# A change to a kernel

A Trainium2 kernel in Tile for eight cores. Each change is traced through the code before it is run; then its result is given, and at the end why.

## The inputs

From the reference program:

~~~python
kernel_name = 'mk_xattn_ffn_d2_seqx_r8_87b434'
~~~

The reference program's inputs, by name, type and shape, before any split over the cores:

~~~text
x: bfloat16 [32, 64, 512]
ctx_4096: bfloat16 [32, 64, 512]
L0_xattn_Wq: bfloat16 [512, 4096]
L0_xattn_bq: bfloat16 [4096]
L0_xattn_Wkv: bfloat16 [512, 2048]
L0_xattn_bkv: bfloat16 [2048]
L0_xattn_Wo: bfloat16 [4096, 512]
L0_xattn_bo: bfloat16 [512]
L0_ffn_gate_w: bfloat16 [512, 8]
L0_ffn_up_w: bfloat16 [512, 1024]
L0_ffn_down_w: bfloat16 [1024, 512]
L0_ffn_fc1_w: bfloat16 [512, 256]
L0_ffn_fc2_w: bfloat16 [256, 512]
L0_ffn_expert_w: bfloat16 [256, 256]
L0_ffn_ln_gamma: bfloat16 [512]
L0_ffn_ln_beta: bfloat16 [512]
L1_xattn_wq: bfloat16 [512, 512]
L1_xattn_wk: bfloat16 [128, 512]
L1_xattn_wv: bfloat16 [128, 512]
L1_xattn_wo: bfloat16 [512, 512]
L1_xattn_ln_w: bfloat16 [512]
L1_ffn_W_gate: bfloat16 [512, 8]
L1_ffn_b_gate: bfloat16 [8]
L1_ffn_W_e: bfloat16 [8, 512, 512]
L1_ffn_b_e: bfloat16 [8, 512]
~~~

## The kernel

This version passes the check below.

~~~python
import numpy as np
from concourse import mybir
from concourse.libnrt import PhysicalAddress, get_dma_mask_from_physical, logical_to_physical_core_id
from concourse.kernels.custom_comms.operand import DstId, remote_transfer
BF = mybir.dt.bfloat16
H16 = mybir.dt.float16
F32 = mybir.dt.float32
ALU = mybir.AluOpType
ACT = mybir.ActivationFunctionType
AX = mybir.AxisListType
POOL = mybir.EngineType.Pool
CORES = ("core_a", "core_b", "hbm")
EPS = 1e-5
def input_shard_spec():
    return {"x": (CORES, None, None), "ctx_4096": (CORES, None, None)}
def _pa(arm, rank):
    lg = arm.logical - arm.logical % 8 + rank
    return PhysicalAddress.from_phys(logical_to_physical_core_id(lg % 128, arm.node_id_4, trn_type="TRN2"))
def _mask(arm, rank):
    return get_dma_mask_from_physical(_pa(arm, rank).phys, _pa(arm, 0).phys)
def kernel(tc, ins, outs):
    nc = tc.nc
    out = outs[0].rearrange("b s d -> (b s) d").rearrange("(c t p) d -> p c t d", t=2, p=128)
    with (
        tc.sbuf_pool(name="w", bufs=1) as W,
        tc.sbuf_pool(name="big", bufs=4) as BIG,
        tc.sbuf_pool(name="kv8p", bufs=2) as KV8,
        tc.sbuf_pool(name="wo8p", bufs=4) as WO8,
        tc.sbuf_pool(name="a", bufs=1) as A,
        tc.psum_pool(name="ps", bufs=1) as P,
    ):
        _kernel(tc, nc, ins, out, W, BIG, KV8, WO8, A, P)
def _kernel(tc, nc, ins, out, W, BIG, KV8, WO8, A, P):
    nbufs = {"ac0": 1, "ac1": 1, "m0": 1, "x": 1, "m1": 2, "t0": 1, "t1": 1}
    def pst(tag, shape=(128, 512), dt=F32):
        return P.tile(list(shape), dt, name=tag, bufs=nbufs[tag])
    xf = ins["x"].rearrange("b s d -> (b s) d").rearrange("(t p) d -> p t d", p=128)
    cf = ins["ctx_4096"].rearrange("b s d -> (b s) d").rearrange("(t p) d -> p t d", p=128)
    ctx = A.tile([128, 2, 512], BF, name="ctx", tag="prep")
    xb = [A.tile([128, 512], BF, name=f"xb{t}", tag=f"res{t}") for t in range(2)]
    smk = A.tile([128, 128], BF, name="smk")
    smq = A.tile([128, 128], BF, name="smq")
    ident = A.tile([128, 128], BF, name="ident")
    ident16 = A.tile([128, 128], H16, name="ident16")
    warm = A.tile([128, 512], BF, name="warm", tag="vd")
    nc.vector.memset(smk[:], 0.0)
    nc.vector.memset(smq[:], 0.0)
    nc.vector.memset(warm[:], 0.0)
    nc.gpsimd.memset(ident[:], 0.0)
    nc.gpsimd.affine_select(out=ident[:], in_=ident[:], compare_op=ALU.not_equal, fill=1.0, base=0,
                            pattern=[[-1, 128]], channel_multiplier=1)
    nc.vector.tensor_copy(out=ident16[:], in_=ident[:])
    wkv_d = ins["L0_xattn_Wkv"].rearrange("(k p) c -> p k c", p=128)
    Wk0 = KV8.tile([128, 4, 1024], BF, name="kv8")
    Wv0 = KV8.tile([128, 4, 1024], BF, name="kv8")
    with tc.manual_schedule(engines={mybir.EngineType.SP}):
        nc.sync.dma_start(out=ctx[:], in_=cf)
        for lo, hi in ((0, 256), (256, 512), (512, 1024)):
            nc.sync.dma_start(out=Wk0[:, :, lo:hi], in_=wkv_d[:, :, lo:hi])
            if lo == 0:
                nc.sync.dma_start(out=smk[0:16, :], in_=ins["L0_xattn_bkv"].rearrange("(h d) -> h d", d=128))
        for t in range(2):
            nc.sync.dma_start(out=xb[t][:], in_=xf[:, t])
        nc.sync.dma_start(out=smq[0:32, :], in_=ins["L0_xattn_bq"].rearrange("(h d) -> h d", d=128))
        nc.sync.dma_start(out=smq[32:36, :], in_=ins["L1_xattn_ln_w"].rearrange("(h d) -> h d", d=128))
        nc.sync.dma_start(out=Wv0[:], in_=wkv_d[:, :, 1024:2048])
    wq_d = ins["L0_xattn_Wq"].rearrange("(k p) c -> p k c", p=128)
    wo_d = ins["L0_xattn_Wo"].rearrange("(h p) c -> p h c", p=128)
    Wq, Wo = [None] * 4, [None] * 4
    def ld_q(i):
        Wq[i] = BIG.tile([128, 4, 1024], BF, name="big")
        nc.sync.dma_start(out=Wq[i][:], in_=wq_d[:, :, i * 1024:(i + 1) * 1024])
    def ld_o(i):
        Wo[i] = WO8.tile([128, 8, 512], BF, name="wo8")
        nc.sync.dma_start(out=Wo[i][:], in_=wo_d[:, i * 8:(i + 1) * 8, :])
    def load(name, key, kt, cols, pool=None):
        t = pool.tile([128, kt, cols], BF, name="kv8") if pool else W.tile([128, kt, cols], BF, name=name)
        nc.sync.dma_start(out=t[:], in_=ins[key].rearrange("(k p) c -> p k c", p=128))
        return t
    def load_bc(name, ap, cols):
        t = W.tile([128, cols], BF, name=name)
        nc.sync.dma_start(out=t[:], in_=ap[:].partition_broadcast(128))
        return t
    raw8 = W.tile([128, 8, 512], BF, name="raw8", tag="raw8")
    w1 = {}
    with tc.manual_schedule(engines={mybir.EngineType.SP}):
        ld_q(0)
        ld_q(1)
        ld_o(0)
        bo = load_bc("bo", ins["L0_xattn_bo"], 512)
        ld_q(2)
        for nm, rows in (("wk", 128), ("wv", 128), ("wo", 512), ("wq", 512)):
            if rows == 128:
                t = W.tile([128, 1, 512], BF, name="raw_" + nm)
            else:
                t = raw8[:, 4 * (nm == "wo"):4 * (nm == "wo") + 4]
            nc.sync.dma_start(out=t[:, :, :], in_=ins["L1_xattn_" + nm].rearrange("(t p) c -> p t c", p=128))
            w1[nm] = t
        ld_o(1)
        ld_q(3)
        ld_o(2)
        ld_o(3)
        gate0 = load("gate0", "L0_ffn_gate_w", 4, 8)
        fc1 = load("fc1", "L0_ffn_fc1_w", 4, 256)
        up = load("up", "L0_ffn_up_w", 4, 1024, KV8)
        exw = load("exw", "L0_ffn_expert_w", 2, 256)
        fc2 = load("fc2", "L0_ffn_fc2_w", 2, 512)
        gamma = load_bc("gamma", ins["L0_ffn_ln_gamma"], 512)
        beta = load_bc("beta", ins["L0_ffn_ln_beta"], 512)
        down = load("down", "L0_ffn_down_w", 8, 512, KV8)
        bgate = load_bc("bgate", ins["L1_ffn_b_gate"], 8)
        gate1 = load("gate1", "L1_ffn_W_gate", 4, 8)
        be = W.tile([128, 8, 512], BF, name="be", tag="raw8")
        nc.sync.dma_start(out=be[:], in_=ins["L1_ffn_b_e"][:].partition_broadcast(128))
        We = []
        we_d = ins["L1_ffn_W_e"].rearrange("e (k p) h -> p e k h", p=128)
        for e2 in range(4):
            wt = BIG.tile([128, 2, 4, 512], BF, name="big")
            for e in range(2):
                nc.sync.dma_start(out=wt[:, e], in_=we_d[:, e2 * 2 + e])
            We.append(wt)
    mhalf = A.tile([128, 1], F32, name="mhalf")
    nc.vector.memset(mhalf[:], -0.5)
    mq = A.tile([128, 8], BF, name="mq")
    nc.gpsimd.memset(mq[:], 1.0)
    nc.gpsimd.affine_select(out=mq[:], in_=mq[:], compare_op=ALU.is_ge, fill=0.0, base=0,
                            pattern=[[-16, 8]], channel_multiplier=1)
    nc.gpsimd.affine_select(out=mq[:], in_=mq[:], compare_op=ALU.is_ge, fill=0.0, base=15,
                            pattern=[[16, 8]], channel_multiplier=-1)
    onesbd = A.tile([128, 4, 8, 16], BF, name="onesbd")
    nc.gpsimd.memset(onesbd[:], 0.0)
    for j in range(4):
        nc.gpsimd.memset(onesbd[0:64, j, 2 * j, :], 1.0)
        nc.gpsimd.memset(onesbd[64:128, j, 2 * j + 1, :], 1.0)
    def rstd_of(pool, src, tag, a=1.0, b=EPS):
        st = pool.tile([128, 6], F32, name="st" + tag)
        mvv = pool.tile([128, 2], F32, name="mv" + tag)
        ve = pool.tile([128, 1], F32, name="ve" + tag)
        rs = pool.tile([128, 1], F32, name="rs" + tag)
        nc.vector.bn_stats(out=st[:], in_=src)
        nc.vector.bn_aggr(out=mvv[:], in_=st[:])
        nc.vector.tensor_scalar(out=ve[:], in0=mvv[:, 1:2], scalar1=a, scalar2=b, op0=ALU.mult, op1=ALU.add)
        nc.gpsimd.tensor_tensor(out=rs[:], in0=ve[:], in1=mhalf[:], op=ALU.pow)
        return mvv[:, 0:1], rs[:]
    def norm_x(pool, src, tag, a=1.0, b=EPS):
        m, rs = rstd_of(pool, src, tag, a, b)
        xn = pool.tile([128, 512], H16, name="xn" + tag)
        nc.vector.tensor_scalar(out=xn[:], in0=src, scalar1=m, scalar2=rs, op0=ALU.subtract, op1=ALU.mult)
        return xn
    def trans(tag, src, dst, ptag, eng=None):
        tp = pst(ptag, (128, 4, 128), H16)
        for k in range(4):
            nc.tensor.transpose(tp[:, k, :], src[:, k * 128:(k + 1) * 128], ident16[:])
        nc.vector.tensor_copy(out=dst, in_=tp[:])
    cT = A.tile([128, 4, 256], BF, name="cT")
    acc = [pst("ac0"), pst("ac1")]
    kbd = A.tile([128, 4, 8, 64], BF, name="kbd")
    vbd = A.tile([128, 4, 4, 8, 16], BF, name="vbd")
    wq1T = W.tile([128, 4, 4, 128], BF, name="wq1T")
    wo1T = W.tile([128, 4, 512], BF, name="wo1T")
    xres, oTs, box = [], {}, {}
    def wo(g, t):
        for h in range(g * 4, g * 4 + 4):
            nc.tensor.matmul(acc[t][:], lhsT=oTs[g, t][:, h % 4], rhs=Wo[h // 8][:, h % 8, :],
                             start=(h == 0), stop=(h == 31))
    with tc.sbuf_pool(name="h", bufs=1, reuse_waits="tile") as Hp:
        def ht(t, shape, dt, name, bufs=1):
            return Hp.tile(list(shape), dt, name=f"{name}_{t}", bufs=bufs)
        xnT = A.tile([128, 4, 256], H16, name="xnT")
        kT = A.tile([128, 8, 256], BF, name="kT")
        v = A.tile([128, 2, 1024], BF, name="v")
        ckv = A.tile([128, 16], F32, name="ckv")
        cq = A.tile([128, 36], F32, name="cq")
        with tc.manual_schedule(engines={mybir.EngineType.PE}):
            ps = pst("m1")
            for i in range(7):
                nc.tensor.matmul(ps[:], lhsT=warm[:, 0:128], rhs=warm[:], start=True, stop=True)
            for t in range(2):
                tp = pst("t%d" % t, (128, 4, 128), BF)
                for k in range(4):
                    nc.tensor.transpose(tp[:, k, :], ctx[:, t, k * 128:(k + 1) * 128], ident[:])
                if t == 0:
                    nc.scalar.copy(out=cT[:, :, t * 128:(t + 1) * 128], in_=tp[:])
                else:
                    nc.vector.tensor_copy(out=cT[:, :, t * 128:(t + 1) * 128], in_=tp[:])
            xn = [norm_x(Hp, xb[t][:], f"_{t}") for t in range(2)]
            for g2 in range(4):
                ps = pst("m0" if g2 % 2 else "x")
                for i in range(2):
                    g = g2 * 2 + i
                    for k in range(4):
                        nc.tensor.matmul(ps[:, i * 256:(i + 1) * 256], lhsT=Wk0[:, k, g * 128:(g + 1) * 128], rhs=cT[:, k, :],
                                         start=(k == 0), stop=(k == 3))
                if g2 == 0:
                    tp = pst("m1", (128, 128), BF)
                    nc.tensor.transpose(tp[:], smk[:], ident[:])
                    nc.vector.tensor_copy(out=ckv[:], in_=tp[:, 0:16])
                for i in range(2):
                    g = g2 * 2 + i
                    nc.scalar.activation(out=kT[:, g, :], in_=ps[:, i * 256:(i + 1) * 256], func=ACT.Identity,
                                         bias=ckv[:, g:g + 1])
            tp = pst("m1", (128, 128), BF)
            nc.tensor.transpose(tp[:], smq[:], ident[:])
            nc.vector.tensor_copy(out=cq[:], in_=tp[:, 0:36])
            for i in range(4):
                t, c = i // 2, i % 2
                ps = pst("m1")
                for k in range(4):
                    nc.tensor.matmul(ps[:], lhsT=cT[:, k, t * 128:(t + 1) * 128],
                                     rhs=Wv0[:, k, c * 512:(c + 1) * 512], start=(k == 0), stop=(k == 3))
                nc.vector.tensor_copy(out=v[:, t, c * 512:(c + 1) * 512], in_=ps[:])
                if i < 2:
                    trans("0", xn[i], xnT[:, :, i * 128:(i + 1) * 128], "t%d" % i)
        for t in range(2):
            xr = A.tile([128, 512], F32, name=f"S0{t}")
            nc.gpsimd.tensor_tensor(out=xr[:], in0=xb[t][:], in1=bo[:], op=ALU.add)
            xres.append(xr)
        sc0 = 1.0 / np.sqrt(128.0)
        pns = {}
        def att_q(g, t, qtag, stag, eng):
            qT = Hp.tile([128, 2, 4, 64], BF, name="qT", bufs=3)
            ps = pst(qtag, (128, 4, 128))
            for i in range(4):
                h = g * 4 + i
                for k in range(4):
                    nc.tensor.matmul(ps[:, i], lhsT=Wq[h // 8][:, k, (h % 8) * 128:(h % 8 + 1) * 128],
                                     rhs=xnT[:, k, t * 128:(t + 1) * 128], start=(k == 0), stop=(k == 3))
            if eng == "v":
                for b in range(2):
                    nc.vector.tensor_tensor(out=qT[:, b], in0=ps[:, :, b * 64:(b + 1) * 64],
                                            in1=cq[:, g * 4:g * 4 + 4].unsqueeze(2).broadcast_to([128, 4, 64]), op=ALU.add)
            else:
                for i in range(4):
                    nc.scalar.activation(out=qT[:, :, i, :], in_=ps[:, i].rearrange("p (b l) -> p b l", b=2), func=ACT.Identity,
                                         bias=cq[:, g * 4 + i:g * 4 + i + 1])
            ps = pst(stag, (128, 2, 2, 64))
            for hp in range(2):
                for b2 in range(2):
                    b = t * 2 + b2
                    nc.tensor.matmul(ps[:, hp, b2, :], lhsT=qT[:, b2, hp * 2:hp * 2 + 2, :],
                                     rhs=kT[:, g, b * 64:(b + 1) * 64], start=True, stop=True)
            ps = ps[:].rearrange("p b c k -> p (b c) k")
            mx = Hp.tile([128, 4], F32, name="mx", bufs=3)
            sm = Hp.tile([128, 4, 64], F32, name="sm", bufs=3)
            p = Hp.tile([128, 4, 64], H16, name="p", bufs=3)
            pn = Hp.tile([128, 4, 64], H16, name="pn", bufs=3)
            sums = Hp.tile([128, 4], F32, name="sums", bufs=3)
            rc = Hp.tile([128, 4], F32, name="rc", bufs=3)
            nc.vector.reduce_max(out=mx[:], in_=ps, axis=AX.X)
            nc.vector.tensor_tensor(out=sm[:], in0=ps, in1=mx[:].unsqueeze(2).broadcast_to([128, 4, 64]), op=ALU.subtract)
            nc.scalar.activation(out=p[:], in_=sm[:], func=ACT.Exp, scale=sc0)
            nc.vector.reduce_sum(out=sums[:], in_=p[:], axis=AX.X)
            nc.vector.reciprocal(out=rc[:], in_=sums[:])
            nc.gpsimd.tensor_tensor(out=pn[:], in0=p[:], in1=rc[:].unsqueeze(2).broadcast_to([128, 4, 64]), op=ALU.mult)
            pns[g, t] = pn
        def att_o(g, t, ttag):
            pn = pns.pop((g, t))
            tp = pst(ttag, (128, 2, 128), H16)
            for i in range(2):
                nc.tensor.transpose(tp[:, i, :], pn[:, 2 * i:2 * i + 2, :], ident16[:])
            pT = Hp.tile([128, 2, 128], H16, name="pT", bufs=3)
            nc.vector.tensor_copy(out=pT[:], in_=tp[:])
            oT = oTs[g, t] = Hp.tile([128, 4, 2, 64], BF, name=f"oT{t}", bufs=4)
            po = [pst("m1", (128, 4, 64)) for _ in range(2)]
            for b2 in range(2):
                nc.tensor.matmul(po[b2][:], lhsT=v[b2 * 64:(b2 + 1) * 64, t, g * 128:(g + 1) * 128],
                                 rhs=pT[b2 * 64:(b2 + 1) * 64], start=True, stop=True)
            for b2 in range(2):
                nc.scalar.activation(out=oT[:, :, b2, :], in_=po[b2][:], func=ACT.Identity, bias=ckv[:, 8 + g:9 + g])
        wkT = W.tile([128, 4, 128], BF, name="wkT")
        wvT = W.tile([128, 4, 128], BF, name="wvT")
        k1T = A.tile([128, 4, 64], BF, name="k1T")
        vd = A.tile([128, 4, 128], BF, name="vd", tag="vd")
        def prep_kv():
            cTd = box["cTd"] = A.tile([128, 4, 4, 2, 64], BF, name="cTd", tag="prep")
            for nm, dst in (("wk", wkT), ("wv", wvT)):
                tp = pst("t1", (128, 4, 128), BF)
                for k in range(4):
                    nc.tensor.transpose(tp[:, k, :], w1[nm][:, 0, k * 128:(k + 1) * 128], ident[:])
                nc.vector.tensor_copy(out=dst[:], in_=tp[:])
            for i in range(2):
                nc.gpsimd.tensor_copy(out=cTd[:, :, :, i, :], in_=cT[:].rearrange("p k (b l) -> p k b l", b=4))
        def prep_kv2():
            ps = pst("t1")
            for k in range(4):
                nc.tensor.matmul(ps[:, 0:256], lhsT=wkT[:, k, :], rhs=cT[:, k, :], start=(k == 0), stop=(k == 3))
            nc.vector.tensor_copy(out=k1T[:], in_=ps[:, 0:256].rearrange("p (b l) -> p b l", b=4))
            for b in range(4):
                nc.gpsimd.tensor_tensor(out=kbd[:, b], in0=k1T[:, b:b + 1, :].broadcast_to([128, 8, 64]),
                                        in1=mq[:].unsqueeze(2).broadcast_to([128, 8, 64]), op=ALU.mult)
        def prep_kv3():
            ps = pst("t1")
            for b in range(4):
                for k in range(4):
                    nc.tensor.matmul(ps[:, b * 128:(b + 1) * 128], lhsT=box["cTd"][:, k, b], rhs=wvT[:, k, :], start=(k == 0), stop=(k == 3))
            nc.vector.tensor_copy(out=vd[:].rearrange("p b c -> p (b c)"), in_=ps[:])
            for b in range(4):
                nc.gpsimd.tensor_tensor(out=vbd[:, b].rearrange("p j g d -> p j (g d)"),
                                        in0=vd[:, b:b + 1].broadcast_to([128, 4, 128]),
                                        in1=onesbd[:].rearrange("p j g d -> p j (g d)"), op=ALU.mult)
        def prep_q(t):
            tp = pst("t1", (128, 4, 128), BF)
            for k in range(4):
                nc.tensor.transpose(tp[:, k, :], w1["wq"][:, t, k * 128:(k + 1) * 128], ident[:])
            for k in range(4):
                nc.vector.tensor_scalar(
                    out=wq1T[:, k, :, t * 32:(t + 1) * 32].rearrange("p r (g d) -> p g r d", g=2),
                    in0=tp[:, k, :].rearrange("p (g r d) -> p g r d", g=2, r=4),
                    scalar1=cq[:, 32 + k:33 + k], scalar2=None, op0=ALU.mult)
        def prep_o(r):
            tp = pst("t1", (128, 4, 128), BF)
            for t in range(4):
                nc.tensor.transpose(tp[:, t, :], box["wop"][:, t, r, :], ident[:])
            nc.vector.tensor_copy(out=wo1T[:, r], in_=tp[:].rearrange("p t c -> p (t c)"))
        def prep_wop():
            wop = box["wop"] = A.tile([128, 4, 4, 128], BF, name="wop", tag="prep")
            for t in range(4):
                nc.gpsimd.tensor_copy(out=wop[:, t].rearrange("p r (g d) -> p r g d", g=8),
                                      in_=w1["wo"][:, t, :].rearrange("p (g r d) -> p r g d", g=8, r=4))
        def run(units, qtags, stag, ttag, eng, extra):
            n = len(units)
            for i in range(n + 2):
                if i < n:
                    att_q(*units[i], qtags[i % len(qtags)], stag, eng)
                if 1 <= i < n + 1:
                    att_o(*units[i - 1], ttag)
                for fn in extra.get(i, ()):
                    fn()
                if i >= 2:
                    wo(*units[i - 2])
        x1, x2, x3, nT1 = [None] * 2, [None] * 2, [None] * 2, [None] * 2
        def x1_of(t):
            x1[t] = A.tile([128, 512], F32, name=f"S1{t}")
            nc.vector.tensor_tensor(out=x1[t][:], in0=acc[t][:], in1=xres[t][:], op=ALU.add)
            xn = norm_x(Hp, x1[t][:], f"_{t}")
            nT1[t] = ht(t, (128, 4, 128), H16, "nT", 2)
            trans("", xn, nT1[t][:], f"t{t}")
        def ffn(t):
            nT = nT1[t]
            x1b = A.tile([128, 512], F32, name=f"S0{t}")
            nc.gpsimd.tensor_tensor(out=x1b[:], in0=x1[t][:], in1=beta[:], op=ALU.add)
            ps = pst(f"t{t}")
            for c in range(2):
                for k in range(4):
                    nc.tensor.matmul(ps[:, c * 128:(c + 1) * 128], lhsT=fc1[:, k, c * 128:(c + 1) * 128], rhs=nT[:, k, :],
                                     start=(k == 0), stop=(k == 3))
            for k in range(4):
                nc.tensor.matmul(ps[:, 256:264], lhsT=nT[:, k, :], rhs=gate0[:, k, :], start=(k == 0), stop=(k == 3))
            lat = ht(t, (128, 2, 128), BF, "lat")
            nc.vector.tensor_copy(out=lat[:].rearrange("p a b -> p (a b)"), in_=ps[:, 0:256])
            lg = ht(t, (128, 8), F32, "lg")
            nc.vector.tensor_copy(out=lg[:], in_=ps[:, 256:264])
            hT = ht(t, (128, 8, 128), BF, "hT")
            for half in range(2):
                ps = pst(f"ac{t}" if half else f"m{t}")
                for i in range(4):
                    c = half * 4 + i
                    for k in range(4):
                        nc.tensor.matmul(ps[:, i * 128:(i + 1) * 128], lhsT=up[:, k, c * 128:(c + 1) * 128], rhs=nT[:, k, :],
                                         start=(k == 0), stop=(k == 3))
                rl = ht(t, (128, 512), BF, "m1", 4)
                nc.scalar.activation(out=rl[:], in_=ps[:], func=ACT.Relu)
                nc.vector.tensor_tensor(out=hT[:, half * 4:half * 4 + 4, :].rearrange("p a b -> p (a b)"), in0=rl[:], in1=rl[:], op=ALU.mult)
                if half == 0:
                    ps = pst(f"t{t}")
                    for c in range(2):
                        for k in range(2):
                            nc.tensor.matmul(ps[:, c * 128:(c + 1) * 128], lhsT=exw[:, k, c * 128:(c + 1) * 128], rhs=lat[:, k, :],
                                             start=(k == 0), stop=(k == 1))
                    eo = ht(t, (128, 2, 128), BF, "eo")
                    nc.scalar.copy(out=eo[:].rearrange("p a b -> p (a b)"), in_=ps[:, 0:256])
            top = ht(t, (128, 8), F32, "top")
            nc.vector.max(out=top[:], in_=lg[:])
            rw = ht(t, (128, 1), F32, "rw")
            nc.vector.tensor_tensor(out=rw[:], in0=top[:, 0:1], in1=top[:, 1:2], op=ALU.add)
            ps = pst(f"t{t}")
            for k in range(2):
                nc.tensor.matmul(ps[:], lhsT=eo[:, k, :], rhs=fc2[:, k, :], start=(k == 0), stop=(k == 1))
            routed = ht(t, (128, 512), F32, "z", 3)
            nc.scalar.activation(out=routed[:], in_=ps[:], func=ACT.Copy, scale=rw[:])
            ps = pst(f"m{t}")
            for c in range(8):
                nc.tensor.matmul(ps[:], lhsT=hT[:, c, :], rhs=down[:, c, :], start=(c == 0), stop=(c == 7))
            f = ht(t, (128, 512), F32, "f")
            nc.vector.tensor_tensor(out=f[:], in0=ps[:], in1=routed[:], op=ALU.add)
            m, rs = rstd_of(Hp, f[:], f"_{t}")
            fg = ht(t, (128, 512), F32, "z", 3)
            nc.vector.scalar_tensor_tensor(out=fg[:], in0=f[:], scalar=m, in1=gamma[:], op0=ALU.subtract, op1=ALU.mult)
            x2[t] = A.tile([128, 512], F32, name=f"S1{t}")
            nc.vector.scalar_tensor_tensor(out=x2[t][:], in0=fg[:], scalar=rs, in1=x1b[:], op0=ALU.mult, op1=ALU.add)
        def attn1(t):
            xn = norm_x(Hp, x2[t][:], f"_{t}", a=1.0 + EPS, b=EPS * EPS)
            nT = ht(t, (128, 4, 128), H16, "nT", 2)
            trans("", xn, nT[:], f"t{t}")
            q1 = ht(t, (128, 2, 4, 64), BF, "q1")
            ps = pst(f"m{t}")
            for r in range(4):
                for k in range(4):
                    nc.tensor.matmul(ps[:, r * 128:(r + 1) * 128], lhsT=wq1T[:, k, r, :], rhs=nT[:, k, :], start=(k == 0), stop=(k == 3))
            nc.scalar.copy(out=q1[:].rearrange("p b r l -> p r b l"), in_=ps[:].rearrange("p (r b l) -> p r b l", r=4, b=2))
            oT1 = ht(t, (128, 4, 2, 64), BF, "oT1")
            for b2 in range(2):
                po = pst(f"ac{t}", (128, 2, 2, 2, 64))
                for rp in range(2):
                    ps = pst(f"m{t}", (128, 8, 64))
                    nc.tensor.matmul(ps[:], lhsT=q1[:, b2, rp * 2:rp * 2 + 2, :], rhs=kbd[:, 2 * t + b2], start=True, stop=True)
                    mx = ht(t, (128, 8), F32, "mx", 2)
                    sm = ht(t, (128, 8, 64), F32, "z", 3)
                    p = ht(t, (128, 8, 64), H16, "m1", 4)
                    nc.vector.reduce_max(out=mx[:], in_=ps[:], axis=AX.X)
                    nc.vector.tensor_tensor(out=sm[:], in0=ps[:], in1=mx[:].unsqueeze(2).broadcast_to([128, 8, 64]), op=ALU.subtract)
                    nc.scalar.activation(out=p[:], in_=sm[:], func=ACT.Exp, scale=0.25)
                    tp = pst(f"t{t}", (128, 4, 128), H16)
                    for j in range(4):
                        nc.tensor.transpose(tp[:, j, :], p[:, 2 * j:2 * j + 2, :], ident16[:])
                    pT = ht(t, (128, 4, 128), H16, "m1", 4)
                    nc.scalar.copy(out=pT[:], in_=tp[:])
                    for i, mat in ((0, vbd[:, 2 * t + b2]), (1, onesbd)):
                        for j in range(4):
                            nc.tensor.matmul(po[:, i, rp], lhsT=mat[:, j], rhs=pT[:, j, :], start=(j == 0), stop=(j == 3))
                rc = ht(t, (128, 256), F32, "z", 3)
                nc.vector.reciprocal(out=rc[:], in_=po[:, 1].rearrange("p a r l -> p (a r l)"))
                nc.vector.tensor_tensor(out=oT1[:, :, b2, :], in0=po[:, 0].rearrange("p a r l -> p (a r) l"),
                                        in1=rc[:].rearrange("p (a l) -> p a l", a=4), op=ALU.mult)
            ps = pst(f"m{t}")
            for r in range(4):
                nc.tensor.matmul(ps[:], lhsT=oT1[:, r], rhs=wo1T[:, r], start=(r == 0), stop=(r == 3))
            x3[t] = A.tile([128, 512], F32, name=f"S0{t}")
            nc.vector.tensor_tensor(out=x3[t][:], in0=ps[:], in1=x2[t][:], op=ALU.add)
        res = [A.tile([128, 512], BF, name=f"res{t}", tag=f"res{t}") for t in range(2)]
        mnT, mk = [None] * 2, [None] * 2
        def moe_gate(t):
            xn = norm_x(Hp, x3[t][:], f"_{t}")
            nT = mnT[t] = ht(t, (128, 4, 128), H16, "nT", 2)
            trans("", xn, nT[:], f"t{t}")
            ps = pst(f"t{t}")
            for k in range(4):
                nc.tensor.matmul(ps[:, 0:8], lhsT=nT[:, k, :], rhs=gate1[:, k, :], start=(k == 0), stop=(k == 3))
            lg = ht(t, (128, 8), F32, "lg")
            nc.vector.tensor_tensor(out=lg[:], in0=ps[:, 0:8], in1=bgate[:], op=ALU.add)
            top = ht(t, (128, 8), F32, "top")
            nc.vector.max(out=top[:], in_=lg[:])
            mk[t] = ht(t, (128, 8), F32, "mk")
            nc.vector.tensor_scalar(out=mk[t][:], in0=lg[:], scalar1=top[:, 1:2], scalar2=0.5, op0=ALU.is_ge, op1=ALU.mult)
        def moe_full(t):
            macc = None
            for e in range(8):
                ps = pst(("m0", "x", "ac0")[e % 3])
                for k in range(4):
                    nc.tensor.matmul(ps[:], lhsT=mnT[t][:, k, :], rhs=We[e // 2][:, e % 2, k, :], start=(k == 0), stop=(k == 3))
                z = ht(t, (128, 512), F32, "z", 3)
                nc.vector.tensor_tensor(out=z[:], in0=ps[:], in1=be[:, e], op=ALU.add)
                y = ht(t, (128, 512), BF, "m1", 4)
                nc.scalar.activation(out=y[:], in_=z[:], func=ACT.Relu, scale=mk[t][:, e:e + 1])
                if macc is None:
                    macc = y
                else:
                    n = ht(t, (128, 512), BF, "m1", 4) if e < 7 else ht(t, (128, 512), F32, "f")
                    nc.gpsimd.tensor_tensor(out=n[:], in0=macc[:], in1=y[:], op=ALU.add)
                    macc = n
            nc.vector.tensor_tensor(out=res[t][:], in0=macc[:], in1=x3[t][:], op=ALU.add)
        def moe_half(t, hf):
            c = slice(hf * 256, hf * 256 + 256)
            macc = None
            for e2 in range(4):
                ps = pst(f"m{t}" if e2 % 3 else f"ac{t}", (128, 2, 256))
                for e in range(2):
                    for k in range(4):
                        nc.tensor.matmul(ps[:, e], lhsT=mnT[t][:, k, :], rhs=We[e2][:, e, k, c], start=(k == 0), stop=(k == 3))
                z = ht(t, (128, 2, 256), F32, "z", 3)
                nc.vector.tensor_tensor(out=z[:], in0=ps[:], in1=be[:, 2 * e2:2 * e2 + 2, c], op=ALU.add)
                y = ht(t, (128, 2, 256), BF, "m1", 4)
                for e in range(2):
                    nc.scalar.activation(out=y[:, e], in_=z[:, e], func=ACT.Relu, scale=mk[t][:, 2 * e2 + e:2 * e2 + e + 1])
                if macc is None:
                    macc = y
                elif e2 < 3:
                    n = ht(t, (128, 2, 256), BF, "m1", 4)
                    nc.vector.tensor_tensor(out=n[:], in0=macc[:], in1=y[:], op=ALU.add)
                    macc = n
                    if e2 == 2:
                        xs = ht(t, (128, 256), F32, "xs")
                        nc.gpsimd.tensor_tensor(out=xs[:], in0=macc[:, 0], in1=x3[t][:, c], op=ALU.add)
                        xs2 = ht(t, (128, 256), F32, "xs2")
                        nc.gpsimd.tensor_tensor(out=xs2[:], in0=macc[:, 1], in1=xs[:], op=ALU.add)
                else:
                    xs3 = ht(t, (128, 256), F32, "xs")
                    nc.vector.tensor_tensor(out=xs3[:], in0=y[:, 0], in1=xs2[:], op=ALU.add)
                    nc.vector.tensor_tensor(out=res[t][:, c], in0=y[:, 1], in1=xs3[:], op=ALU.add)
        order = "AAABAABAABA"
        cnt = {"A": 0, "B": 0}
        units = []
        for c in order:
            units.append((cnt[c], "AB".index(c)))
            cnt[c] += 1
        extra = {5: (prep_kv,), 6: (prep_kv2,), 7: (prep_kv3, prep_wop), 8: (lambda: prep_q(0), lambda: prep_q(1)),
                 9: (lambda: prep_q(2), lambda: prep_q(3)), 10: (lambda: prep_o(0), lambda: prep_o(1)),
                 11: (lambda: prep_o(2), lambda: prep_o(3))}
        run(units, ("m0", "x"), "t0", "t1", "s", extra)
        x1_of(0)
        ffn(0)
        attn1(0)
        moe_gate(0)
        run([(g, 1) for g in range(cnt["B"], 8)], ("x",), "t1", "t1", "s", {})
        x1_of(1)
        ffn(1)
        attn1(1)
        gath = [WO8.tile([128, 7, 512], BF, name="wo8"), WO8.tile([128, 2, 7, 256], BF, name="wo8")]
        for t in range(2):
            g2 = gath[t][:].rearrange("p a c -> p (a c)") if t == 0 else gath[t][:].rearrange("p a b c -> p (a b c)")
            for c in range(4):
                nc.vector.memset(g2[:, c * 896:(c + 1) * 896], 0.0)
        pid = nc.sync.partition_id()
        with tc.collective(replica_groups=[list(range(8))], shared_outs=[gath[0][:], gath[1][:]], sems=3) as cc:
            def send(i, src, dst, acq):
                for arm in tc.SwitchCoreId([POOL], n=512):
                    rank = arm.logical % 8
                    root = _pa(arm, 0)
                    if rank != 0:
                        cc.remote_dma_fused([remote_transfer(
                            dst_ids=[DstId(rid=root.rid, pnc=root.pnc)],
                            dma_engine_mask=_mask(arm, rank),
                            remote_sem=cc.sems[i].sem,
                            src=src, dst=dst(rank - 1))])
                    else:
                        cc.wait_entry_barrier(synchronizes=[acq])
                        cc.wait_inc(cc.sems[i], sum(_mask(arm, r).bit_count() for r in range(1, 8)), acquire=[acq])
            moe_full(0)
            send(0, res[0][:], lambda r: gath[0][:, r], gath[0][:])
            nc.sync.dma_start(out=out[:, 0, 0], in_=res[0][:], cond=(pid == 0))
            nc.sync.dma_start(out=out[:, 1:8, 0], in_=gath[0][:], cond=(pid == 0))
            moe_gate(1)
            for hf in range(2):
                c = slice(hf * 256, hf * 256 + 256)
                moe_half(1, hf)
                send(1 + hf, res[1][:, c], lambda r: gath[1][:, hf, r], gath[1][:, hf])
                nc.sync.dma_start(out=out[:, 0, 1, c], in_=res[1][:, c], cond=(pid == 0))
                nc.sync.dma_start(out=out[:, 1:8, 1, c], in_=gath[1][:, hf], cond=(pid == 0))
~~~

## The check

Each version is built for the chip and then run in the instruction-level simulator with its race detector on. The run must end, and the outputs must be finite and agree with the reference within bounds. A version can fail by a data race, a semaphore race, a deadlock, NaN or inf, wrong values, a read of memory that it has not written, or a refusal by the build. The simulator fills memory that was never written with NaN and refuses most reads of bytes that still belong to an earlier tile. Tile gives a tile its slot at its first write; tiles of one tag take their slots in the order in which the code first writes them, while other ready work may be reordered; a deadlock over slots is found when the kernel is built.

## Change 1, to the kernel above

~~~diff
--- before.py
+++ after.py
@@ -49,7 +49,6 @@
     nc.gpsimd.memset(ident[:], 0.0)
     nc.gpsimd.affine_select(out=ident[:], in_=ident[:], compare_op=ALU.not_equal, fill=1.0, base=0,
                             pattern=[[-1, 128]], channel_multiplier=1)
-    nc.vector.tensor_copy(out=ident16[:], in_=ident[:])
     wkv_d = ins["L0_xattn_Wkv"].rearrange("(k p) c -> p k c", p=128)
     Wk0 = KV8.tile([128, 4, 1024], BF, name="kv8")
     Wv0 = KV8.tile([128, 4, 1024], BF, name="kv8")
@@ -89,13 +88,6 @@
         ld_o(0)
         bo = load_bc("bo", ins["L0_xattn_bo"], 512)
         ld_q(2)
-        for nm, rows in (("wk", 128), ("wv", 128), ("wo", 512), ("wq", 512)):
-            if rows == 128:
-                t = W.tile([128, 1, 512], BF, name="raw_" + nm)
-            else:
-                t = raw8[:, 4 * (nm == "wo"):4 * (nm == "wo") + 4]
-            nc.sync.dma_start(out=t[:, :, :], in_=ins["L1_xattn_" + nm].rearrange("(t p) c -> p t c", p=128))
-            w1[nm] = t
         ld_o(1)
         ld_q(3)
         ld_o(2)
@@ -108,6 +100,13 @@
         gamma = load_bc("gamma", ins["L0_ffn_ln_gamma"], 512)
         beta = load_bc("beta", ins["L0_ffn_ln_beta"], 512)
         down = load("down", "L0_ffn_down_w", 8, 512, KV8)
+        for nm, rows in (("wk", 128), ("wv", 128), ("wo", 512), ("wq", 512)):
+            if rows == 128:
+                t = W.tile([128, 1, 512], BF, name="raw_" + nm)
+            else:
+                t = raw8[:, 4 * (nm == "wo"):4 * (nm == "wo") + 4]
+            nc.sync.dma_start(out=t[:, :, :], in_=ins["L1_xattn_" + nm].rearrange("(t p) c -> p t c", p=128))
+            w1[nm] = t
         bgate = load_bc("bgate", ins["L1_ffn_b_gate"], 8)
         gate1 = load("gate1", "L1_ffn_W_gate", 4, 8)
         be = W.tile([128, 8, 512], BF, name="be", tag="raw8")
@@ -171,7 +170,8 @@
         v = A.tile([128, 2, 1024], BF, name="v")
         ckv = A.tile([128, 16], F32, name="ckv")
         cq = A.tile([128, 36], F32, name="cq")
-        with tc.manual_schedule(engines={mybir.EngineType.PE}):
+        with tc.manual_schedule(engines={mybir.EngineType.PE, mybir.EngineType.DVE}):
+            nc.vector.tensor_copy(out=ident16[:], in_=ident[:])
             ps = pst("m1")
             for i in range(7):
                 nc.tensor.matmul(ps[:], lhsT=warm[:, 0:128], rhs=warm[:], start=True, stop=True)
@@ -183,7 +183,10 @@
                     nc.scalar.copy(out=cT[:, :, t * 128:(t + 1) * 128], in_=tp[:])
                 else:
                     nc.vector.tensor_copy(out=cT[:, :, t * 128:(t + 1) * 128], in_=tp[:])
-            xn = [norm_x(Hp, xb[t][:], f"_{t}") for t in range(2)]
+            tp = pst("m1", (128, 128), BF)
+            nc.tensor.transpose(tp[:], smk[:], ident[:])
+            nc.vector.tensor_copy(out=ckv[:], in_=tp[:, 0:16])
+            xn = [None] * 2
             for g2 in range(4):
                 ps = pst("m0" if g2 % 2 else "x")
                 for i in range(2):
@@ -191,17 +194,17 @@
                     for k in range(4):
                         nc.tensor.matmul(ps[:, i * 256:(i + 1) * 256], lhsT=Wk0[:, k, g * 128:(g + 1) * 128], rhs=cT[:, k, :],
                                          start=(k == 0), stop=(k == 3))
-                if g2 == 0:
-                    tp = pst("m1", (128, 128), BF)
-                    nc.tensor.transpose(tp[:], smk[:], ident[:])
-                    nc.vector.tensor_copy(out=ckv[:], in_=tp[:, 0:16])
                 for i in range(2):
                     g = g2 * 2 + i
                     nc.scalar.activation(out=kT[:, g, :], in_=ps[:, i * 256:(i + 1) * 256], func=ACT.Identity,
                                          bias=ckv[:, g:g + 1])
+                if g2 < 2:
+                    xn[g2] = norm_x(Hp, xb[g2][:], f"_{g2}")
             tp = pst("m1", (128, 128), BF)
             nc.tensor.transpose(tp[:], smq[:], ident[:])
             nc.vector.tensor_copy(out=cq[:], in_=tp[:, 0:36])
+            for t in range(2):
+                trans("0", xn[t], xnT[:, :, t * 128:(t + 1) * 128], "t%d" % t)
             for i in range(4):
                 t, c = i // 2, i % 2
                 ps = pst("m1")
@@ -209,8 +212,6 @@
                     nc.tensor.matmul(ps[:], lhsT=cT[:, k, t * 128:(t + 1) * 128],
                                      rhs=Wv0[:, k, c * 512:(c + 1) * 512], start=(k == 0), stop=(k == 3))
                 nc.vector.tensor_copy(out=v[:, t, c * 512:(c + 1) * 512], in_=ps[:])
-                if i < 2:
-                    trans("0", xn[i], xnT[:, :, i * 128:(i + 1) * 128], "t%d" % i)
         for t in range(2):
             xr = A.tile([128, 512], F32, name=f"S0{t}")
             nc.gpsimd.tensor_tensor(out=xr[:], in0=xb[t][:], in1=bo[:], op=ALU.add)
@@ -400,28 +401,31 @@
             nc.scalar.copy(out=q1[:].rearrange("p b r l -> p r b l"), in_=ps[:].rearrange("p (r b l) -> p r b l", r=4, b=2))
             oT1 = ht(t, (128, 4, 2, 64), BF, "oT1")
             for b2 in range(2):
-                po = pst(f"ac{t}", (128, 2, 2, 2, 64))
+                po = pst(f"ac{t}", (128, 4, 64))
                 for rp in range(2):
                     ps = pst(f"m{t}", (128, 8, 64))
                     nc.tensor.matmul(ps[:], lhsT=q1[:, b2, rp * 2:rp * 2 + 2, :], rhs=kbd[:, 2 * t + b2], start=True, stop=True)
                     mx = ht(t, (128, 8), F32, "mx", 2)
                     sm = ht(t, (128, 8, 64), F32, "z", 3)
                     p = ht(t, (128, 8, 64), H16, "m1", 4)
+                    pn = ht(t, (128, 8, 64), H16, "m1", 4)
+                    su = ht(t, (128, 8), F32, "su", 2)
+                    rc = ht(t, (128, 8), F32, "rc", 2)
                     nc.vector.reduce_max(out=mx[:], in_=ps[:], axis=AX.X)
                     nc.vector.tensor_tensor(out=sm[:], in0=ps[:], in1=mx[:].unsqueeze(2).broadcast_to([128, 8, 64]), op=ALU.subtract)
                     nc.scalar.activation(out=p[:], in_=sm[:], func=ACT.Exp, scale=0.25)
+                    nc.vector.reduce_sum(out=su[:], in_=p[:], axis=AX.X)
+                    nc.vector.reciprocal(out=rc[:], in_=su[:])
+                    eng = nc.vector if t == 1 and b2 + rp == 2 else nc.gpsimd
+                    eng.tensor_tensor(out=pn[:], in0=p[:], in1=rc[:].unsqueeze(2).broadcast_to([128, 8, 64]), op=ALU.mult)
                     tp = pst(f"t{t}", (128, 4, 128), H16)
                     for j in range(4):
-                        nc.tensor.transpose(tp[:, j, :], p[:, 2 * j:2 * j + 2, :], ident16[:])
+                        nc.tensor.transpose(tp[:, j, :], pn[:, 2 * j:2 * j + 2, :], ident16[:])
                     pT = ht(t, (128, 4, 128), H16, "m1", 4)
                     nc.scalar.copy(out=pT[:], in_=tp[:])
-                    for i, mat in ((0, vbd[:, 2 * t + b2]), (1, onesbd)):
-                        for j in range(4):
-                            nc.tensor.matmul(po[:, i, rp], lhsT=mat[:, j], rhs=pT[:, j, :], start=(j == 0), stop=(j == 3))
-                rc = ht(t, (128, 256), F32, "z", 3)
-                nc.vector.reciprocal(out=rc[:], in_=po[:, 1].rearrange("p a r l -> p (a r l)"))
-                nc.vector.tensor_tensor(out=oT1[:, :, b2, :], in0=po[:, 0].rearrange("p a r l -> p (a r) l"),
-                                        in1=rc[:].rearrange("p (a l) -> p a l", a=4), op=ALU.mult)
+                    for j in range(4):
+                        nc.tensor.matmul(po[:, rp * 2:rp * 2 + 2, :], lhsT=vbd[:, 2 * t + b2, j], rhs=pT[:, j, :], start=(j == 0), stop=(j == 3))
+                nc.scalar.copy(out=oT1[:, :, b2, :], in_=po[:])
             ps = pst(f"m{t}")
             for r in range(4):
                 nc.tensor.matmul(ps[:], lhsT=oT1[:, r], rhs=wo1T[:, r], start=(r == 0), stop=(r == 3))
@@ -487,21 +491,24 @@
                     xs3 = ht(t, (128, 256), F32, "xs")
                     nc.vector.tensor_tensor(out=xs3[:], in0=y[:, 0], in1=xs2[:], op=ALU.add)
                     nc.vector.tensor_tensor(out=res[t][:, c], in0=y[:, 1], in1=xs3[:], op=ALU.add)
-        order = "AAABAABAABA"
+        order = "AAAABAAAA"
         cnt = {"A": 0, "B": 0}
         units = []
         for c in order:
             units.append((cnt[c], "AB".index(c)))
             cnt[c] += 1
-        extra = {5: (prep_kv,), 6: (prep_kv2,), 7: (prep_kv3, prep_wop), 8: (lambda: prep_q(0), lambda: prep_q(1)),
-                 9: (lambda: prep_q(2), lambda: prep_q(3)), 10: (lambda: prep_o(0), lambda: prep_o(1)),
-                 11: (lambda: prep_o(2), lambda: prep_o(3))}
-        run(units, ("m0", "x"), "t0", "t1", "s", extra)
+        run(units, ("m0", "x"), "t0", "t1", "s", {})
         x1_of(0)
         ffn(0)
-        attn1(0)
-        moe_gate(0)
-        run([(g, 1) for g in range(cnt["B"], 8)], ("x",), "t1", "t1", "s", {})
+        nb = cnt["B"]
+        extra = {1: (prep_kv,), 2: (prep_kv2, prep_wop), 3: (prep_kv3, lambda: prep_q(0), lambda: prep_q(1)),
+                 4: (lambda: prep_q(2), lambda: prep_q(3), lambda: prep_o(0), lambda: prep_o(1)),
+                 5: (lambda: prep_o(2), lambda: prep_o(3))}
+        run([(g, 1) for g in range(nb, 5)], ("x",), "t1", "t1", "s", extra)
+        with tc.high_priority():
+            attn1(0)
+            moe_gate(0)
+        run([(g, 1) for g in range(5, 8)], ("x",), "t1", "t1", "s", {})
         x1_of(1)
         ffn(1)
         attn1(1)
~~~

### Trace

1. The diff, hunk by hunk.
   - The `ident16` copy leaves the top of the kernel.
   - The `wk`/`wv`/`wo`/`wq` loads move behind `down` on SP.
   - The prologue's manual schedule gains DVE. The `ident16` copy enters it, the `smk` transpose moves before the K loop, `norm_x` moves after g2=0 and 1, and the two `trans` calls move before the V loop.
   - `attn1` normalises before the transpose: new `pn` (tag `m1_t`), `su_t` and `rc_t`; `po` shrinks to (128,4,64); the `onesbd` matmuls go.
   - The unit order becomes "AAAABAAAA". The prep calls move to a second run over g=1..4. `attn1(0)` and `moe_gate(0)` are put under `high_priority`, and a third run covers g=5..7.

2. `ident16`. Its first reader is `trans("0", ...)`. Is it written before that? The copy is first in the block, and its source `ident` comes from Pool with no PE or DVE work in front. The f32-free bf16-to-fp16 copy is SBUF to SBUF on DVE. The copy still writes the same tile and is traced ahead of that reader, so the dependency follows it.

3. SP order. `up` waits for Wk0's `kv8` slot and `down` for Wv0's, both released by prologue matmuls. Then come wk, wv, wo, wq, bgate, gate1 and `be`. `be` has tag `raw8` and waits for all readers of `raw8`: `prep_q(0..3)` and `prep_wop`. Does anything those need sit behind `be`? `ffn(0)` needs gate0, fc1, up, exw, fc2, gamma, beta and down, all ahead. `moe_gate(0)` needs bgate and gate1, also ahead. `We` lies behind `be` and waits for the `Wq` slots, whose last readers are in the third run; its users are the MoE loops after that. No cycle on SP.

4. Fixed orders in the prologue.
   - PE: 7 warm matmuls, ctx transposes, smk, K groups g2=0..3, smq, trans 0, trans 1, V i=0..3.
   - DVE: ident16, cT half 1, ckv, norm 0, norm 1, cq, trans copies 0 and 1, v copies.

   Can the two cross? K group g2=2 needs the `x` slot, freed by ACT reading `ckv`; the `ckv` copy is ahead of both norms. The norms wait for the `xb` DMA and Pool's `pow`. That needs `mhalf`, memset earlier with no input. Trans 0 on PE needs xn[0], which precedes the cq copy on DVE, and cq needs only the smq transpose already issued. `m1` has two slots, used in the order warm, smk, smq, V; each is freed by an earlier DVE copy. The orders agree.

5. Tag `prep` has one slot: ctx, cTd, wop. The old code ran `prep_kv3, prep_wop`; now extra 2 holds `(prep_kv2, prep_wop)` and extra 3 holds `prep_kv3`, which still reads `box["cTd"][:, k, b]`. So wop is written in program text before cTd's last read. Does this close a cycle? wop's first write waits for cTd's release, which depends on all accessors including prep_kv3's matmuls. Those need cTd, wvT and the `t1` bank. Earlier `t1` users are the kv tiles and attention tiles; the first to need wop is `prep_o(0)`, in extra 4, after kv3's tile. Nothing before kv3 reads wop.

   Pool and PE are not under a manual schedule here, so attention's `pn` products can go past the waiting wop copies. kv3 runs, cTd is released, wop is written, then prep_o and `be` follow. It is a delay, not a cycle, and cTd is not overwritten early.

6. Loop counts. Order has eight A and one B, so nb=1. Run 2 has n=4 and i=0..5, and extras 1..5 all fire. Unit (4,1) at i=3 is finished by `wo` at i=5. Run 3 does g=5,6,7. For acc[1], h=0 with start comes in run 1 and h=31 with stop in run 3; `ac1` is used by nobody else until `x1_of(1)`. `attn1(0)` uses m0, t0 and ac0, run 2 uses x, t1, m1 and ac1, so the banks are disjoint.

7. High priority. `attn1(0)` needs wq1T, kbd, vbd and wo1T, all written in run 2's extras, before it in code. Raising its priority cannot make it ready earlier, and its `_0` tags and banks follow `ffn(0)` in code order.

8. `attn1` arithmetic. `p` is [128 (r,l), 8 g, 64 k]; `su` sums k per g, and `rc` broadcasts over k. The product is on Pool or DVE with SBUF operands only, so Pool touches no PSUM. Transposing `pn[:, 2j:2j+2, :]` gives [(2 g,k),(r,l)]; `vbd[..., j]` has 8*16=128 columns. Output `po[:, rp*2:rp*2+2, :]` is 128 columns: rp=0 takes 0..127, rp=1 takes 128..255. The start at rp=1 clears the bank's bits but not its data, by the Trainium skill's PSUM page, and the rp=0 group is complete. The ACT copy fills `oT1[:, :, b2, :]`, shape (128,4,64), for r=0..3. This equals dividing afterwards.

9. Tag `m1_t`, four slots: p0, pn0, pT0, p1, then pn1 reuses p0's slot, freed by the sum and product; pT1 reuses pn0's, freed by the transposes. The third pair, b2=1 rp=0, behaves alike. This closes.

10. Space, bytes per partition, with 32-byte padding.
    - W: 28,832.
    - BIG + KV8 + WO8: 32,768+16,384+32,768 = 81,920.
    - A: prep 4,096, res 2,048, four small squares 1,024, vd 1,024, onesbd 1,024, cT 2,048, kbd+vbd 8,192, xnT 2,048, kT+v 8,192, S0+S1 8,192, k1T 512, scalars 288, total 38,688.
    - Hp: z 12,288, m1 8,192, oT 8,192, nT 4,096, hT 4,096, f 4,096, q1+oT1 4,096, sm 3,072, qT 3,072, p+pn 3,072, xn 2,048, xs+xs2 2,048, pT 1,536, lat+eo 2,048, small ones 928, new su+rc 256, total 63,136.

    Sum: 212,576. The Trainium skill's SBUF page leaves about 208 KiB, 212,992. It fits by 416 bytes; the growth is 256. The margin is thin but positive.

11. Weighing. The riskiest new access is wop's write into cTd's slot, placed before kv3's read; it is closed by the release depending on every accessor and by `t1`'s order, kv3 before prep_o. The narrow space total is the next risk. No certain fault was found, so a pass is forecast.

Verdict before the run: it passes the check (chance of passing: 74 in 100).

### Result

The version passed the check.

## Why change 1 passed

A near version read memory that it had not written, or went out of bounds:

~~~text
concourse.bass_interp.WorkerFailure: Worker process crashed during simulation: 1 (exit code 1), 2 (exit code 1), 3 (exit code 1), 4 (exit code 1), 5 (exit code 1), 6 (exit code 1), 7 (exit code 1), 8 (exit code 1)
Worker 1 raised RuntimeError: Attempt to read data for sbuf tensor wq1T_225 (id: 49) accessed memory that's uninitialized
(The other workers' errors are in this exception's `raised`, and on stderr.)
~~~

From that version to this one:

~~~diff
--- before.py
+++ after.py
@@ -501,10 +501,13 @@
         x1_of(0)
         ffn(0)
-        attn1(0)
-        moe_gate(0)
-        extra = {1: (prep_kv,), 2: (prep_kv2,), 3: (prep_kv3, prep_wop), 4: (lambda: prep_q(0), lambda: prep_q(1)),
-                 5: (lambda: prep_q(2), lambda: prep_q(3)), 6: (lambda: prep_o(0), lambda: prep_o(1)),
-                 7: (lambda: prep_o(2), lambda: prep_o(3))}
-        run([(g, 1) for g in range(cnt["B"], 8)], ("x",), "t1", "t1", "s", extra)
+        nb = cnt["B"]
+        extra = {1: (prep_kv,), 2: (prep_kv2, prep_wop), 3: (prep_kv3, lambda: prep_q(0), lambda: prep_q(1)),
+                 4: (lambda: prep_q(2), lambda: prep_q(3), lambda: prep_o(0), lambda: prep_o(1)),
+                 5: (lambda: prep_o(2), lambda: prep_o(3))}
+        run([(g, 1) for g in range(nb, 5)], ("x",), "t1", "t1", "s", extra)
+        with tc.high_priority():
+            attn1(0)
+            moe_gate(0)
+        run([(g, 1) for g in range(5, 8)], ("x",), "t1", "t1", "s", {})
         x1_of(1)
         ffn(1)
~~~

The easiest place to break was the new position of `attn1(0)`. It reads `wq1T`, `kbd`, `vbd` and `wo1T`, which only the prep calls write. In this version those calls stand in the `extra` of `run([(g, 1) for g in range(nb, 5)], ...)`. Four units make trips 0 to 5, so entries 1 to 5 all fire, including `prep_q(0)` to `prep_q(3)` and `prep_o(0)` to `prep_o(3)`. Only then comes `with tc.high_priority(): attn1(0)`.

The near version called `attn1(0)` straight after `ffn(0)`, ahead of the run that carried the prep calls. Its message names `wq1T_225` as read while uninitialized. That is the first of the prepared tiles that `attn1` uses, in `lhsT=wq1T[:, k, r, :]`, and no other line reads `wq1T`, so the reader is that matmul.

The rule is Tile's: dependencies follow the accesses as the code traces them. A read traced before any write has no writer to wait for. A read traced after the write waits for it, and raised priority does not remove that dependency.

The other risk was `prep_wop` before `prep_kv3` on the one-slot tag `prep`. The `wop` copies must wait for `prep_kv3`'s read of `cTd`; nothing before that read needs `wop`, so there is no cycle.

On a chip. No chip run of this version is shown, and a pass in the simulator leaves that open.

The trace in hindsight. The forecast was right, and step 7 decided it, with step 6's count showing that all five extras fire. Step 4 is false in "each is freed by an earlier DVE copy": the warm tile has no DVE reader, so its `m1` slot is free once its seven matmuls end; the ckv, cq and v copies free the later ones. The conclusion stands. Step 3 is false for half the slots in "whose last readers are in the third run": `Wq[0]` and `Wq[1]` are last read at g=1 and g=3, in the second run, and only `Wq[2]` and `Wq[3]` in the third; there is still no cycle. Step 10 recounts to 212,576 bytes, a few hundred below about 208 KiB. The passing result settles that the space fits, that the `wop` wait makes no deadlock, and that the joint PE and DVE order does not lock. Step 5 leaned on the scheduler moving Pool work past the waiting copies, which it did not need: what `prep_kv3`'s matmuls wait for from Pool, the `cTd` copies and the `pn` of the units up to (3, 1), stands ahead of the `wop` copies in code order.

To carry over. When a consumer is moved relative to the calls that prepare its constant tiles, check that every writing call is traced before the consumer in code order and that each loop entry carrying one really fires; priority cannot supply a missing earlier writer.
